# A change to a kernel

A Trainium2 kernel in raw Bass. Each change is traced through the code before it is run; then its result is given, and at the end why.

## The inputs

From the reference program:

~~~python
kernel_name = 'mk_pixart_resid_d2_seqx_r4_528a12'
~~~

The reference program's inputs, by name, type and shape:

~~~text
x: float32 [4, 512, 256]
ctx_1024: float32 [4, 64, 256]
condB_tau: float32 [4]
fside_BxS2_0: float32 [4, 64]
L0_xcond_Wq: float32 [256, 256]
L0_xcond_bq: float32 [256]
L0_xcond_Wk: float32 [256, 256]
L0_xcond_bk: float32 [256]
L0_xcond_Wv: float32 [256, 256]
L0_xcond_bv: float32 [256]
L0_xcond_Wo: float32 [256, 256]
L0_xcond_bo: float32 [256]
L0_ffn_W_r: float32 [256, 256]
L0_ffn_W_k: float32 [256, 256]
L0_ffn_W_v: float32 [256, 256]
L0_ffn_mu_r: float32 [256]
L0_ffn_mu_k: float32 [256]
L1_xcond_Wq: float32 [256, 256]
L1_xcond_bq: float32 [256]
L1_xcond_Wk: float32 [256, 256]
L1_xcond_bk: float32 [256]
L1_xcond_Wv: float32 [256, 256]
L1_xcond_bv: float32 [256]
L1_xcond_Wo: float32 [256, 256]
L1_xcond_bo: float32 [256]
L1_ffn_W1: float32 [8, 256, 1024]
L1_ffn_b1: float32 [8, 1024]
L1_ffn_W2: float32 [8, 1024, 256]
L1_ffn_b2: float32 [8, 256]
L1_ffn_Wr: float32 [256, 8]
L1_ffn_br: float32 [8]
~~~

## The kernel

This version passes the check below. Parts that the changes do not touch are left out, as marked.

~~~python
from contextlib import ExitStack
import concourse.bass as bass
from concourse import mybir
F32, BF16 = mybir.dt.float32, mybir.dt.bfloat16
I32, U32 = mybir.dt.int32, mybir.dt.uint32
ALU = mybir.AluOpType
ACT = mybir.ActivationFunctionType
AX_X = mybir.AxisListType.X
P = 128
B, L, S, D = 4, 512, 64, 256
H, E = 16, 16
C = D // P
JT = L // P
NT = B * JT
G = H // C
PAIRS = H // 2
VW = 2 * (E + 1)
X, FF = 8, 1024
KF = FF // P
EPS = 1e-5
REGION = B * L
SLOTS = (2 * B * L - X) // P + X
SPARE = SLOTS - 2 * B * L // P
ROWS = X * REGION + SPARE * P
RW = D + 4
W1ST, W2ND, FIRST, TOKEN = range(D, RW)
PAIR = 2
TILES = PAIR * JT
HALVES = JT // 2
ATT = PAIR * JT
# ... lines 31 to 42 left out
BQ, BK, MU_R, MU_K = (0, 4), (2, 6), 8, 10
COLS = 12
def order_of_stages():
    out = []
    def turns(k, g):
        return [("turn", k, g, h) for h in range(HALVES)]
    def norms(k, g):
        return [("norm", k, g, j) for j in range(JT)]
    def attention(l, start, between):
        first, last = l * ATT, (l + 1) * ATT - 1
# ... lines 53 to 58 stand in the diff
                out.extend([("scores", n + 1), ("shift", n + 1), ("exp", n + 1)])
            else:
                out.extend(between.get(-1, []))
# ... lines 62 to 78 stand in the diff
        if j:
# ... lines 80 to 89 stand in the diff
ADDED = {s: n for n, s in enumerate(x for x in ORDER if x[0] in ("project", "value"))}
class Signal:
    def __init__(self, sem, per):
        self.sem, self.per = sem, per
    def value(self, i, k):
        return i * self.per + k
def build(nc, x_in, ctx_in, tau_in, mats_in, cols_in, vecs_in, w1_in, w2_in, wr_in, out):
    routed = nc.dram_tensor("routed_rows", (ROWS, RW), F32, kind="Internal").ap()
    stack = ExitStack()
    with stack:
# ... lines 100 to 103 left out
        def sem(name):
            return stack.enter_context(nc.semaphore(name))
        def signal(name, per):
            return Signal(sem(name), per)
# ... lines 108 to 123 left out
        vbd = lent(2 * B * PAIRS, VW)
        keys = lent(2 * C, B * S)
# ... lines 126 to 130 left out
        xnT = lent(PAIR, C, L + 1)
# ... lines 132 to 135 left out
        xn = sb("xn", [P, TILES, RW])
# ... lines 137 to 147 left out
        cols = sb("cols", [P, COLS])
        omu = sb("omu", [P, 4])
        wr = sb("wr", [P, C, X])
        tau = sb("tau", [P, B])
# ... lines 152 to 161 left out
        r8 = sb("r8", [P, PAIR, 11, JT, X])
        r1 = sb("r1", [P, PAIR, 10, JT])
        ranks = sb("ranks", [P, PAIR, 2, JT, X])
        chosen = sb("chosen", [P, TILES, X], BF16)
# ... lines 166 to 168 left out
        token = sb("token", [P, NT])
        count = sb("count", [P, X])
        where_ = sb("where", [P, 2, TILES], U32)
# ... lines 172 to 175 left out
        xg = xn[:, 0, :]
# ... lines 177 to 181 left out
        slot_cols = sb("slot_cols", [P, SLOTS, RW - D])
        slot_w = sb("slot_w", [P, SLOTS, 3])
        slot_tok = sb("slot_tok", [P, 1], U32)
        iota_s = sb("iota_s", [P, SLOTS])
        ge = probs[:, 0:SLOTS * X].rearrange("p (s e) -> p s e", e=X)
        gen = probs[:, SLOTS * X:2 * SLOTS * X].rearrange("p (s e) -> p s e", e=X)
        tt = sb("tt", [P, 4, X])
        tti = sb("tti", [P, X], I32)
        st = sb("st", [P, 5, SLOTS])
        slot_row = sb("slot_row", [1, SLOTS], I32)
        slot_exp = sb("slot_exp", [1, SLOTS], I32)
        ps_t = [pb("ps_t0", 512), pb("ps_t1", 512)]
        ps_s = pb("ps_s", 1024)
        ps_p = pb("ps_p", 1024)
# ... lines 196 to 201 stand in the diff
        const_ready = sem("const_ready")
        const_step = sem("const_step")
        split_ready = sem("split_ready")
        pre_step = sem("pre_step")
        pre_mm = sem("pre_mm")
        pre_ev = sem("pre_ev")
        DVE_STEPS = 152
        dve_step = signal("dve_step", DVE_STEPS)
        pool_step = signal("pool_step", 24)
        mv_ready = signal("mv_ready", 24)
        rstd_ready = signal("rstd_ready", 24)
        xn_ready = signal("xn_ready", 32)
        turned = signal("turned", len(TURN))
        turn_read = signal("turn_read", len(TURN))
        q_done = signal("q_done", 2 * PAIR * C)
        q_out = signal("q_out", 2 * PAIR * C)
        kbd_ready = signal("kbd_ready", 2 * PAIR * C)
        s_done = signal("s_done", 2 * ATT * C)
        sub_done = signal("sub_done", 2 * ATT * C)
        exp_done = signal("exp_done", 2 * ATT * C)
        pt_done = signal("pt_done", 2 * ATT * C)
        pt_out = signal("pt_out", 2 * ATT * C)
        pv_done = signal("pv_done", 2 * ATT)
        on_done = signal("on_done", 2 * ATT)
# ... lines 226 to 232 stand in the diff
        rg_done = signal("rg_done", PAIR * 2)
        gate_done = signal("gate_done", PAIR * 2)
        val_done = signal("val_done", PAIR * JT)
        lsub_done = signal("lsub_done", PAIR)
        lexp_done = signal("lexp_done", PAIR)
        gap_done = signal("gap_done", PAIR)
        gexp_done = signal("gexp_done", PAIR)
        chosen_done = signal("chosen_done", PAIR)
        packed_done = signal("packed_done", PAIR)
        rows_free = [sem(f"rows_free{g}") for g in range(PAIR)]
        scattered = [signal(f"scattered{g}", 16 * 2 * JT) for g in range(PAIR)]
# ... lines 244 to 262 left out
        def mixed(w, g, c):
            return (qT, kbd)[w][:, g, c, :]
# ... lines 265 to 272 left out
        def load_expert(eng, e, done):
            at = e * EW
            eng.dma_start(experts[:, at:at + C * FF].rearrange("p (c f) -> p c f", c=C),
                          w1_in[e].rearrange("(c p) f -> p c f", p=P)).then_inc(done, 16)
            eng.dma_start(experts[:, at + C * FF:at + EW].rearrange("p (k d) -> p k d", k=KF),
                          w2_in[e].rearrange("(k p) d -> p k d", p=P)).then_inc(done, 16)
        block = stack.enter_context(nc.Block())
        @block.sync
        def _(sp):
            sp.dma_start(ctxT, ctx_in.rearrange("(c p) (b s) -> p c b s", p=P, b=B)).then_inc(ld_ctx, 16)
            src = mats_in.rearrange("m (c p) n -> p (m c) n", p=P)
            x_tiles = x_in.rearrange("(t p) d -> p t d", p=P)
            sp.dma_start(x[:, 0:TILES, :], x_tiles[:, 0:TILES, :]).then_inc(ld_x[0], 16)
            sp.dma_start(mats[:, 0:FIRST_MATS * C, :], src[:, 0:FIRST_MATS * C, :]).then_inc(ld_mats, 16)
            sp.dma_start(mats[:, FIRST_MATS * C:, :], src[:, FIRST_MATS * C:, :]).then_inc(ld_more, 16)
            sp.dma_start(x[:, TILES:NT, :], x_tiles[:, TILES:NT, :]).then_inc(ld_x[1], 16)
            sp.wait_ge(split_ready, 3)
            for i in range(3):
                sp.dma_start(rows3[i:i + 1, :].rearrange("o (p k) -> o p k", k=VECW), vpart[:, i, :]).then_inc(ld_rows3, 16)
            sp.wait_ge(const_ready, 1)
            sp.dma_start(routed.rearrange("(n p) k -> p n k", p=P),
                         empty[:, :].unsqueeze(1).to_broadcast([P, ROWS // P, RW])).then_inc(ld_fill, 16)
            for e in range(EARLY):
                load_expert(sp, e, ld_early)
            def write_out(i):
                sp.wait_ge(x_done.sem, x_done.value(i, x_done.per))
                sp.dma_start(out[0:B * L, :].rearrange("(t p) d -> p t d", p=P)[:, bass.ds(i * TILES, TILES), :],
                             x[:, bass.ds(i * TILES, TILES), :]).then_inc(xout, 16)
            with sp.Fori(0, B // PAIR - 1) as i:
                write_out(i)
                for g in range(PAIR):
                    sp.wait_ge(scattered[g].sem, scattered[g].value(i, scattered[g].per))
                    sp.sem_inc(rows_free[g], 1)
# ... lines 306 to 324 stand in the diff
            pool.memset(fill, 0.0).then_inc(const_step, 1)
            pool.wait_ge(const_step, 1)
            pool.iota(fill[:, TOKEN:TOKEN + 1], [[0, 1]], base=B * L, channel_multiplier=1,
                      allow_small_or_imprecise_dtypes=True).then_inc(const_ready, 1)
            pool.memset(ident[:, :], 0.0).then_inc(const_step, 1)
# ... lines 330 to 334 left out
            pool.memset(xnT[:, :, :, 0:1], 0.0).then_inc(const_ready, 1)
# ... lines 336 to 340 left out
            pool.affine_select(out=mask[:, :], in_=mask[:, :], compare_op=ALU.is_ge, fill=0.0, base=0,
                               pattern=[[-E, G]], channel_multiplier=1).then_inc(const_step, 1)
            pool.wait_ge(const_step, 6)
            pool.affine_select(out=mask[:, :], in_=mask[:, :], compare_op=ALU.is_ge, fill=0.0, base=E - 1,
                               pattern=[[E, G]], channel_multiplier=-1).then_inc(const_step, 1)
# ... lines 346 to 348 left out
            pool.iota(iota_s[:, :], [[1, SLOTS]], base=0, channel_multiplier=0, allow_small_or_imprecise_dtypes=True).then_inc(const_ready, 1)
            pool.iota(token[:, :], [[P, NT]], base=0, channel_multiplier=1, allow_small_or_imprecise_dtypes=True).then_inc(const_ready, 1)
# ... lines 351 to 353 left out
            for i in range(B // PAIR):
                at = slice(i * TILES, (i + 1) * TILES)
                pool.wait_ge(mv0_ready, (i + 1) * TILES)
                pool.tensor_scalar(rstd0[:, at], mv0[:, at, 1], EPS, None, ALU.add).then_inc(const_step, 1)
                pool.wait_ge(const_step, 8 + i)
                pool.tensor_tensor(rstd0[:, at], rstd0[:, at], halfneg[:, :].to_broadcast([P, TILES]), ALU.pow).then_inc(rstd0_ready, 1)
            pool.wait_ge(pre_ev, PRE_KEYS)
            with pool.Fori(0, B // PAIR) as i:
                def norm(k, g, j):
# ... lines 363 to 368 left out
                    pool.tensor_scalar(veps[:, t:t + 1], mv[:, t, 1:2], EPS, None, ALU.add).then_inc(pool_step.sem, 1)
                    pool.wait_ge(pool_step.sem, pool_step.value(i, n))
                    pool.tensor_tensor(rstd[:, t:t + 1], veps[:, t:t + 1], halfneg[:, :], ALU.pow).then_inc(rstd_ready.sem, 1)
                def block_diagonal_keys(l, g):
                    if l == 1:
                        pool.wait_ge(rg_done.sem, rg_done.value(i, 2 * (g + 1)))
                    for c in range(C):
                        pool.tensor_tensor(
                            kbd[:, g, c, :].rearrange("p (h s) -> p h s", h=G),
                            keys[:, l * C + c, bass.ds((i * PAIR + g) * S, S)].unsqueeze(1).to_broadcast([P, G, S]),
                            mask[:, :].unsqueeze(2).to_broadcast([P, G, S]), ALU.mult).then_inc(kbd_ready.sem, 1)
                def scatter(g, j):
                    if j == 0:
                        pool.wait_ge(packed_done.sem, packed_done.value(i, g + 1))
                        pool.sem_inc(passed, 1)
                        pool.wait_ge(ld_fill, 16)
                    t = g * JT + j
                    for k in range(2):
                        pool.indirect_dma_start(
                            out=routed, out_offset=bass.IndirectOffsetOnAxis(ap=where_[:, k, t:t + 1], axis=0),
                            in_=xn[:, t, :], in_offset=None).then_inc(scattered[g].sem, 16)
                stage_of({"norm": norm, "keys": block_diagonal_keys, "scatter": scatter})
            pool.wait_ge(xout, 16 * (B // PAIR + 1))
            with pool.Fori(0, SLOTS) as s:
                pool.wait_ge(tok_out, s + 1)
                pool.sem_inc(passed, 1)
                pool.indirect_dma_start(out=out, out_offset=bass.IndirectOffsetOnAxis(ap=slot_tok[:, 0:1], axis=0),
                                        in_=ysb[:, :], in_offset=None, compute_op=ALU.add).then_inc(added, 16)
                pool.wait_ge(added, 16 * s + 16)
                pool.sem_inc(ysb_free, 1)
        @block.scalar
        def _(act):
# ... lines 401 to 411 stand in the diff
                    act.activation(to, ps_t[n % 2][:, 0:width], ACT.Copy).then_inc(turn_read.sem, 1)
                def turn(k, g, h):
                    copy_turned(TURN["turn", k, g, h], xnT[:, g, :, 1 + 2 * h * P:1 + 2 * (h + 1) * P], 2 * D)
                def turn_out(n):
                    copy_turned(TURN["turn_out", n], oT[:, n % 2, :, :], D)
                def queries(l, g):
                    for c in range(C):
                        n = (PAIR * l + g) * C + c + 1
                        act.wait_ge(q_done.sem, q_done.value(i, n))
                        act.activation(qT[:, g, c, :], (ps_w, ps_o)[c][:, :], ACT.Identity,
                                       bias=cols[:, BQ[l] + c:BQ[l] + c + 1]).then_inc(q_out.sem, 1)
                def exp(n):
                    for c in range(C):
# ... lines 425 to 427 left out
                        act.activation(probs[:, c * 512:(c + 1) * 512], shifted[:, c * 512:(c + 1) * 512],
                                       ACT.Exp).then_inc(exp_done.sem, 1)
# ... lines 430 to 436 left out
                def before(g):
                    act.wait_ge(turn_read.sem, turn_read.value(i, TURN["turn", 1, g, HALVES - 1] + 1))
                    for w in range(2):
                        for c in range(C):
                            act.activation(mixed(w, g, c), xnT[:, g, c, 0:L], ACT.Copy,
                                           scale=omu[:, 2 * (1 - w) + c:2 * (1 - w) + c + 1]).then_inc(prev_done.sem, 1)
                def key(g):
# ... lines 444 to 450 stand in the diff
                        act.wait_ge(rg_done.sem, rg_done.value(i, g * 2 + half + 1))
                        act.activation(gate_of(g, half), ps_p[:, half * 512:(half + 1) * 512], ACT.Tanh,
# ... lines 453 to 463 stand in the diff
                          "before": before, "key": key, "gate": gate, "logits": logits, "choose": choose,
                          "ranks": ranked})
            def xgT_out(n_done):
                act.wait_ge(xt_done, n_done)
                act.activation(xgT, ps_t[0][:, 0:D].rearrange("p (c t) -> p c t", c=C), ACT.Copy).then_inc(xt_out, 1)
# ... lines 469 to 476 left out
            with act.Fori(0, SLOTS - 2) as s:
# ... lines 478 to 482 left out
            act.wait_ge(ht_done, SLOTS - 1)
            gelu(SLOTS - 1, 0)
            gelu(SLOTS - 1, 1)
        @block.tensor
        def _(pe):
# ... lines 488 to 503 left out
            for l in range(2):
                for b in range(B):
                    bank = (ps_w, ps_o)[m % 2]
                    pe.wait_ge(pre_ev, PRE_KEYS - B + B * m if m < 2 else PRE_KEYS + 2 * (m - 1))
                    for k in range(C):
                        pe.matmul(bank[:, 0:D], ctxT[:, k, b, :], mat(WV[l], k), start=(k == 0), stop=False)
                    pe.matmul(bank[:, 0:D], ones3, rows3[:, BV[l]:BV[l] + D], start=False, stop=True).then_inc(pre_mm, 1)
# ... lines 511 to 516 stand in the diff
                    if bank in frees:
                        signal_, n = frees[bank]
                        pe.wait_ge(signal_.sem, signal_.value(i, n))
                def turn_bank(n):
                    if n >= 2:
                        pe.wait_ge(turn_read.sem, turn_read.value(i, n - 1))
# ... lines 523 to 530 left out
                def turn(k, g, h):
                    pe.wait_ge(xn_ready.sem, xn_ready.value(i, k * TILES + g * JT + 2 * h + 2))
                    transposed(TURN["turn", k, g, h], [xn[:, g * JT + 2 * h + m, 0:D] for m in range(2)])
                def queries(l, g):
                    pe.wait_ge(turn_read.sem, turn_read.value(i, TURN["turn", 2 * l, g, HALVES - 1] + 1))
                    for c in range(C):
                        n = (PAIR * l + g) * C + c + 1
                        wait_free("wo"[c])
                        for k in range(C):
                            mm = pe.matmul((ps_w, ps_o)[c][:, :], mat(WQ[l], k)[:, c * P:(c + 1) * P],
                                           xnT[:, g, k, 1:L + 1], start=(k == 0), stop=(k == C - 1))
                        mm.then_inc(q_done.sem, 1)
                        frees["wo"[c]] = (q_out, n)
                def scores(n):
                    l, g, j = n // ATT, n % ATT // JT, n % JT
# ... lines 546 to 548 left out
                    if n == ATT:
                        pe.wait_ge(relu_done.sem, relu_done.value(i, PAIR * C))
                    for c in range(C):
# ... lines 552 to 555 left out
                        pe.matmul(ps_s[:, c * 512:(c + 1) * 512].rearrange("p (h s) -> p h s", h=G), quarter[:, :],
                                  rows3[:, bass.ds((i * PAIR + g) * S + DELTA, S)].unsqueeze(1).to_broadcast([3, G, S]),
                                  start=False, stop=True).then_inc(s_done.sem, 1)
                def turn_probs(n):
                    if n == ATT:
# ... lines 561 to 568 left out
                def values(n):
                    l, g = n // ATT, n % ATT // JT
                    wait_free("o")
                    for a in range(PAIRS):
                        if a % (PAIRS // C) == 0:
                            pe.wait_ge(pt_out.sem, pt_out.value(i, n * C + a // (PAIRS // C) + 1))
                        mm = pe.matmul(ps_o[:, a * VW:(a + 1) * VW], probsT[:, a, :],
                                       vbd[:, bass.ds((i * PAIR + g) * PAIRS + (l * B * PAIRS + a), 1), :].rearrange("p a w -> p (a w)"),
# ... lines 577 to 579 left out
                def turn_out(n):
                    pe.wait_ge(on_done.sem, on_done.value(i, n + 1))
                    transposed(TURN["turn_out", n], [onorm])
                def project(n):
                    l = n // ATT
                    pe.wait_ge(turn_read.sem, turn_read.value(i, TURN["turn_out", n] + 1))
                    wait_free("w")
                    for k in range(C):
                        pe.matmul(ps_w[:, 0:D], oT[:, n % 2, k, :], mat(WO[l], k), start=(k == 0), stop=False)
# ... lines 589 to 595 stand in the diff
                        pe.wait_ge(relu_done.sem, relu_done.value(i, g * C))
                    for c in range(C):
                        for k in range(C):
                            mm = pe.matmul(ps_s[:, c * L:(c + 1) * L], mat(FK, k)[:, c * P:(c + 1) * P], mixed(0, g, k),
# ... lines 600 to 606 stand in the diff
                        pe.wait_ge(gate_done.sem, gate_done.value(i, g * 2))
                    for j in range(JT):
                        for k in range(C):
                            mm = pe.matmul(ps_p[:, j * D:(j + 1) * D], mixed(1, g, k)[:, j * P:(j + 1) * P], mat(FR, k),
                                           start=(k == 0), stop=(k == C - 1))
                        if j % 2:
                            mm.then_inc(rg_done.sem, 1)
                def value(g, j):
                    if j == 0:
                        pe.wait_ge(kact_done.sem, kact_done.value(i, (g + 1) * C))
                    wait_free("wo"[j % 2])
                    for k in range(C):
                        mm = pe.matmul((ps_w, ps_o)[j % 2][:, 0:D], kact(g, k)[:, j * P:(j + 1) * P], mat(FV, k),
                                       start=(k == 0), stop=(k == C - 1))
                    mm.then_inc(val_done.sem, 1)
                    frees["wo"[j % 2]] = (x_done, ADDED["value", g, j] + 1)
                def logits(g):
                    n = TURN["logits", g]
                    bank = turn_bank(n)
                    pe.wait_ge(turn_read.sem, turn_read.value(i, TURN["turn", 3, g, HALVES - 1] + 1))
                    for t in range(JT):
                        to = bank[:, t * X:(t + 1) * X]
                        for k in range(C):
                            pe.matmul(to, xnT[:, g, k, 1 + t * P:1 + (t + 1) * P], wr[:, k, :], start=(k == 0), stop=False)
                        mm = pe.matmul(to, ones3, rows3[:, BR:BR + X], start=False, stop=True)
                    mm.then_inc(turned.sem, 1)
                def ranked(g):
                    bank = turn_bank(TURN["ranks", g])
                    pe.wait_ge(chosen_done.sem, chosen_done.value(i, g + 1))
                    picks = chosen[:, g * JT:(g + 1) * JT, :].rearrange("p t e -> p (t e)")
                    pe.matmul(bank[:, 0:JT * X], tri[:, :], picks, start=True, stop=True)
                    pe.matmul(bank[:, JT * X:2 * JT * X], ones[:, :], picks, start=True, stop=True).then_inc(turned.sem, 1)
                stage_of({"turn": turn, "queries": queries, "scores": scores, "turn_probs": turn_probs, "values": values,
# ... lines 640 to 669 left out
            first = expert_of(0)
# ... lines 671 to 686 left out
            with pe.Fori(0, EARLY - 1) as s:
                steady(s)
            pe.wait_ge(ld_late, 32 * (X - 1 - EARLY))
            with pe.Fori(EARLY - 1, X - 2) as s:
                steady(s)
            pe.wait_ge(ld_last, 32)
            with pe.Fori(X - 2, SLOTS - 2) as s:
                steady(s)
            nxt = expert_of(SLOTS - 1)
            pe.wait_ge(gelu_done, 2 * SLOTS - 3)
            pe.wait_ge(xt_out, SLOTS)
            hidden(nxt, 0)
            pe.wait_ge(gelu_done, 2 * SLOTS - 2)
            hidden_transposed()
            hidden(nxt, 1)
            own = expert_of(SLOTS - 2)
            pe.wait_ge(ht_out, 2 * SLOTS - 2)
            pe.wait_ge(ps_y_free, SLOTS - 1)
            result(own)
            pe.wait_ge(gelu_done, 2 * SLOTS)
            hidden_transposed()
            own = expert_of(SLOTS - 1)
            pe.wait_ge(ht_out, 2 * SLOTS)
            pe.wait_ge(ps_y_free, SLOTS)
# ... lines 711 to 725 stand in the diff
            dve.tensor_copy(vpart[:, 1, :], vres[:, 0, :]).then_inc(split_ready, 1)
# ... lines 727 to 733 stand in the diff
                done[0] += TILES
# ... lines 735 to 744 stand in the diff
                    dve.wait_ge(pre_mm, n + 1)
                    for b in range(B):
                        dve.tensor_scalar(keys[:, l * C + c, b * S:(b + 1) * S], (ps_w, ps_o)[n % 2][:, b * S:(b + 1) * S],
                                          cols[:, BK[l] + c:BK[l] + c + 1], tau[:, b:b + 1], ALU.add, ALU.mult).then_inc(pre_ev, 1)
                    n += 1
            for l in range(2):
                for b in range(B):
                    dve.wait_ge(pre_mm, n + 1)
                    for q in range(2):
                        half = slice(q * S, (q + 1) * S)
                        at = (l * B + b) * PAIRS
                        to = vbd[half, at:at + PAIRS, q * (E + 1):q * (E + 1) + E]
# ... lines 757 to 762 stand in the diff
            dve.wait_ge(const_ready, 11)
            dve.wait_ge(rstd0_ready, B // PAIR)
            links = [0]
            def mark(ins):
                links[0] += 1
                ins.then_inc(dve_step.sem, 1)
                return links[0]
            def link(b, ins):
                n = mark(ins)
                dve.wait_ge(dve_step.sem, dve_step.value(b, n))
            with dve.Fori(0, B // PAIR) as i:
                links[0] = 0
                def tile_of(t):
                    return x[:, bass.ds(i * TILES + t, 1), :].rearrange("p t d -> p (t d)")
                def statistics(t):
                    dve.sem_inc(passed, 1)
                    link(i, dve.bn_stats(fstat[:, t, :], tile_of(t)))
                    dve.sem_inc(passed, 1)
                    dve.bn_aggr(mv[:, t, :], fstat[:, t, :]).then_inc(mv_ready.sem, 1)
                def norm(k, g, j):
                    t = g * JT + j
                    if k == 0:
                        dve.wait_ge(rows_free[g], i + 1)
                        mean, scale = mv0[:, bass.ds(i * TILES + t, 1), 0], rstd0[:, bass.ds(i * TILES + t, 1)]
                    else:
                        n = (k - 1) * TILES + t + 1
# ... lines 789 to 791 left out
                    dve.tensor_scalar(xn[:, t, 0:D], tile_of(t), mean, scale, ALU.subtract, ALU.mult).then_inc(xn_ready.sem, 1)
                def shift(n):
                    for c in range(C):
# ... lines 795 to 797 left out
                        link(i, dve.tensor_reduce(top, scores, AX_X, ALU.max))
                        if n:
                            dve.wait_ge(exp_done.sem, exp_done.value(i, (n - 1) * C + c + 1))
                        dve.tensor_tensor(shifted[:, c * 512:(c + 1) * 512].rearrange("p (h s) -> p h s", h=G), scores,
                                          top.unsqueeze(2).to_broadcast([P, G, S]), ALU.subtract).then_inc(sub_done.sem, 1)
                def values(n):
                    dve.wait_ge(pv_done.sem, pv_done.value(i, n + 1))
                    sums = ps_o[:, 0:PAIRS * VW].rearrange("p (h w) -> p h w", h=H)
                    link(i, dve.reciprocal(rsum[:, :], sums[:, :, E]))
                    dve.tensor_tensor(onorm[:, :].rearrange("p (h e) -> p h e", h=H), sums[:, :, 0:E],
                                      rsum[:, :].unsqueeze(2).to_broadcast([P, H, E]), ALU.mult).then_inc(on_done.sem, 1)
                def project(n):
                    t = n % ATT
                    dve.wait_ge(pr_done.sem, pr_done.value(i, n + 1))
# ... lines 812 to 824 stand in the diff
                        dve.tensor_tensor(kact(g, c), kact(g, c), kact(g, c), ALU.mult).then_inc(kact_done.sem, 1)
                def value(g, j):
                    t = g * JT + j
                    dve.wait_ge(val_done.sem, val_done.value(i, t + 1))
                    dve.wait_ge(gate_done.sem, gate_done.value(i, g * 2 + j // 2 + 1))
                    link(i, dve.scalar_tensor_tensor(out=gated, in0=gate_of(g, j // 2)[:, j % 2 * D:(j % 2 + 1) * D], scalar=1.0,
                                                     in1=(ps_w, ps_o)[j % 2][:, 0:D], op0=ALU.add, op1=ALU.mult))
                    dve.scalar_tensor_tensor(out=tile_of(t), in0=gated, scalar=0.5, in1=tile_of(t),
                                             op0=ALU.mult, op1=ALU.add).then_inc(x_done.sem, 1)
                    dve.wait_ge(x_done.sem, x_done.value(i, ADDED["value", g, j] + 1))
                    statistics(t)
                def spread(a):
                    return a.unsqueeze(2).to_broadcast([P, JT, X])
                def along(a):
                    return a.unsqueeze(1).to_broadcast([P, JT, X])
                def pick(g, p, top, first, hot, t1, t2):
                    link(i, dve.tensor_reduce(r1[:, g, top], r8[:, g, p], AX_X, ALU.max))
                    link(i, dve.tensor_tensor(r8[:, g, t1], r8[:, g, p], spread(r1[:, g, top]), ALU.is_equal))
                    link(i, dve.scalar_tensor_tensor(out=r8[:, g, t2], in0=r8[:, g, t1], scalar=float(-X),
# ... lines 844 to 871 stand in the diff
                        mark(dve.tensor_tensor(r8[:, g, 8, t], ranks[:, g, 0, t], count[:, :], ALU.add))
                        link(i, dve.tensor_tensor(count[:, :], ranks[:, g, 1, t], count[:, :], ALU.add))
                    link(i, dve.tensor_tensor(r8[:, g, 9], r8[:, g, 8], along(region[:, :]), ALU.add))
                    for k in range(2):
                        link(i, dve.tensor_tensor(r8[:, g, 4 + k], r8[:, g, 9], r8[:, g, 3 + 4 * k], ALU.mult))
                        link(i, dve.tensor_reduce(r1[:, g, 3 + k], r8[:, g, 4 + k], AX_X, ALU.add))
                        link(i, dve.tensor_copy(where_[:, k, g * JT:(g + 1) * JT], r1[:, g, 3 + k]))
                    dve.sem_inc(packed_done.sem, 1)
                stage_of({"norm": norm, "shift": shift, "values": values, "project": project,
                          "mix": mix, "key": key, "value": value, "choose": choose, "places": places})
                assert links[0] == DVE_STEPS, links[0]
            done[0] = 0
            def tstep(ins):
                done[0] += 1
                ins.then_inc(tab_step, 1)
                dve.wait_ge(tab_step, done[0])
            def over_slots(a):
                return a.unsqueeze(1).to_broadcast([P, SLOTS, X])
            tstep(dve.tensor_scalar(tt[:, 0, :], count[:, :], float(P - 1), None, ALU.add))
# ... lines 891 to 895 left out
            tstep(dve.tensor_tensor_scan(tt[:, 3, :], tt[:, 2, :], tt[:, 1, :], 0.0, ALU.mult, ALU.add))
            tstep(dve.tensor_tensor(ge, iota_s[:, :].unsqueeze(2).to_broadcast([P, SLOTS, X]),
                                    over_slots(tt[:, 3, :]), ALU.is_ge))
            tstep(dve.tensor_reduce(st[:, 0, :], ge, AX_X, ALU.add))
            tstep(dve.tensor_tensor(gen, ge, over_slots(tt[:, 1, :]), ALU.mult))
            tstep(dve.tensor_reduce(st[:, 1, :], gen, AX_X, ALU.add))
            tstep(dve.tensor_tensor(st[:, 2, :], iota_s[:, :], st[:, 1, :], ALU.subtract))
            tstep(dve.scalar_tensor_tensor(out=st[:, 3, :], in0=st[:, 0, :], scalar=float(REGION // P), in1=st[:, 2, :],
                                           op0=ALU.mult, op1=ALU.add))
            tstep(dve.tensor_scalar(st[:, 4, :], st[:, 0, :], float(X - 1), None, ALU.min))
            dve.tensor_scalar(slot_row[:, :], st[0:1, 3, :], float(P), None, ALU.mult).then_inc(tables, 1)
# ... lines 907 to 922 left out
            def weigh(s):
                dve.wait_ge(wi_out, s + 1)
                expert = st[:, 4, bass.ds(s, 1)]
                for k, (col, test) in enumerate([(0, ALU.is_equal), (1, ALU.not_equal)]):
                    dve.tensor_scalar(column(slot_w, s, k), column(slot_cols, s, FIRST - D), expert,
                                      column(slot_cols, s, col), test, ALU.mult).then_inc(tab_step, 1)
                dve.wait_ge(tab_step, SLOT_STEPS * s + (TABS + 2))
                dve.tensor_tensor(column(slot_w, s, 2), column(slot_w, s, 0), column(slot_w, s, 1), ALU.add).then_inc(tab_step, 1)
                dve.wait_ge(ysb_free, s + 1)
                dve.tensor_copy(slot_tok[:, :], column(slot_cols, s, TOKEN - D)).then_inc(tab_step, 1)
                dve.wait_ge(tab_step, SLOT_STEPS * s + (TABS + 4))
                dve.wait_ge(y_done, s + 1)
                dve.tensor_scalar(ysb[:, :], ps_w[:, 0:D], column(slot_w, s, 2), None, ALU.mult).then_inc(ps_y_free, 1)
# ... lines 936 to 946 left out
def kernel(**inputs):
# ... lines 948 to 958 left out
    cols = np.ascontiguousarray(np.concatenate([get(n).reshape(C, P) for n in by_col]).T)
# ... lines 960 to 967 left out
    args = [nc.dram_tensor(n, a.shape, mybir.dt.from_np(a.dtype), kind="ExternalInput").ap() for n, a in arrays.items()]
    args.append(nc.dram_tensor("out_x", (B * L + P, D), F32, kind="ExternalOutput").ap())
# ... lines 970 to 972 left out
~~~

## The check

Each version is built for the chip and then run in the instruction-level simulator with its race detector on. The run must end, and the outputs must be finite and agree with the reference within bounds. A version can fail by a data race, a semaphore race, a deadlock, NaN or inf, wrong values, a read of memory that it has not written, or a refusal by the build. The simulator fills memory that was never written with NaN and refuses most reads of bytes that still belong to an earlier tile. The race detector takes semaphore waits and drains, with what follows from them, as order. Queue order serves between TensorE's matmuls and transposes, except in the row-tile case below; on another engine it does not order a compute instruction's write after an earlier compute instruction's read, whatever the distance. It also counts as data races, when nothing orders them, two engines on one PSUM bank and 32-partition quadrant, reads included; two matmuls from different row tiles of one tiling mode into one bank and quadrant; and two Pool instructions in which different Q7 cores both read or both write the same 16 partitions, the cores being counted from each operand's start partition. A wait on an engine's compute instruction covers its earlier compute instructions. Most reads of SBUF or PSUM bytes last written under another tensor's name are refused, padding included.

## Change 1, to the kernel above

~~~diff
--- before.py
+++ after.py
@@ -53,6 +53,8 @@
         out.extend([("scores", first), ("shift", first), ("exp", first)] + start)
         for n in range(first, last + 1):
             out.append(("turn_probs", n))
+            if n > first + 1:
+                out.append(("norm", 2 * l + 1, (n - 2 - first) // JT, (n - 2 - first) % JT))
             if n > first:
                 out.append(("turn_out", n - 1))
             if n < last:
@@ -62,17 +64,15 @@
             out.append(("values", n))
             if n > first:
                 out.append(("project", n - 1))
-            if n > first + 1:
-                out.append(("norm", 2 * l + 1, (n - 2 - first) // JT, (n - 2 - first) % JT))
             out.extend(between.get(n - first, []))
         out.extend([("turn_out", last)] + between.get(ATT, []) + [("project", last)])
         out.extend(("norm", 2 * l + 1, PAIR - 1, j) for j in (JT - 2, JT - 1))
     out.extend(norms(0, 0) + turns(0, 0) + [("queries", 0, 0), ("keys", 0, 0), ("keys", 0, 1)] + norms(0, 1))
     attention(0, turns(0, 1) + [("queries", 0, 1)],
-              {JT: [("turn", 1, 0, 0)], JT + 1: [("turn", 1, 0, 1), ("before", 0)], JT + 2: [("mix", 0)],
+              {JT: [("turn", 1, 0, 0)], JT + 1: [("turn", 1, 0, 1), ("before", 0)], JT + 2: [("mix", 0, 0)], JT + 3: [("mix", 0, 1)],
                -1: [("key", 0)], ATT: [("gate", 0)]})
-    out.extend([("value", 0, 0), ("value", 0, 1)] + turns(1, 1) + [("before", 1), ("value", 0, 2), ("value", 0, 3), ("mix", 1)])
-    out.extend(norms(2, 0) + turns(2, 0) + [("key", 1), ("keys", 1, 0), ("queries", 1, 0), ("gate", 1)])
+    out.extend([("value", 0, 0), ("value", 0, 1)] + turns(1, 1) + [("before", 1), ("mix", 1, 0), ("value", 0, 2), ("value", 0, 3)])
+    out.extend([("mix", 1, 1)] + norms(2, 0) + turns(2, 0) + [("key", 1), ("keys", 1, 0), ("queries", 1, 0), ("gate", 1)])
     fill = []
     for j in range(JT):
         fill.append(("value", 1, j))
@@ -80,10 +80,11 @@
             fill.append(("norm", 2, 1, j - 1))
     fill.append(("norm", 2, 1, JT - 1))
     attention(1, fill, {0: [("keys", 1, 1), ("turn", 2, 1, 0)], 1: [("turn", 2, 1, 1), ("queries", 1, 1)],
-                        JT: [("turn", 3, 0, 0)], JT + 1: [("turn", 3, 0, 1), ("logits", 0)], JT + 2: [("choose", 0)],
-                        -1: [("ranks", 0)], ATT: [("places", 0)]})
-    out.extend(turns(3, 1) + [("logits", 1)] + [("scatter", 0, j) for j in range(JT)])
-    out.extend([("choose", 1), ("ranks", 1), ("places", 1)] + [("scatter", 1, j) for j in range(JT)])
+                        JT: [("turn", 3, 0, 0)], JT + 1: [("turn", 3, 0, 1), ("logits", 0), ("choose", 0, 0)],
+                        JT + 2: [("choose", 0, 1)], JT + 3: [("choose", 0, 2)], ATT: [("ranks", 0), ("choose", 0, 3)]})
+    out.extend(turns(3, 1) + [("places", 0), ("logits", 1)] + [("scatter", 0, j) for j in range(JT)])
+    out.extend([("choose", 1, part) for part in range(3)] + [("ranks", 1), ("choose", 1, 3), ("places", 1)])
+    out.extend(("scatter", 1, j) for j in range(JT))
     return out
 ORDER = order_of_stages()
 TURN = {s: n for n, s in enumerate(x for x in ORDER if x[0] in ("turn", "turn_out", "logits", "ranks"))}
@@ -196,6 +197,7 @@
         ps_o = pb("ps_o", 512)
         ps_w = pb("ps_w", 512)
         ld_ctx, ld_mats, ld_more, ld_small, ld_vecs = (sem(n) for n in ("ld_ctx", "ld_mats", "ld_more", "ld_small", "ld_vecs"))
+        ld_wr = sem("ld_wr")
         ld_x = [sem(f"ld_x{i}") for i in range(B // PAIR)]
         ld_rows3, ld_fill, ld_early, ld_late, ld_last = (sem(n) for n in ("ld_rows3", "ld_fill", "ld_early", "ld_late", "ld_last"))
         mv0_ready, rstd0_ready = sem("mv0_ready"), sem("rstd0_ready")
@@ -226,7 +228,8 @@
         pr_done = signal("pr_done", 2 * ATT)
         x_done = signal("x_done", len(ADDED))
         prev_done = signal("prev_done", PAIR * 2 * C)
-        mix_done = signal("mix_done", PAIR * 2 * C)
+        mixk_done = signal("mixk_done", PAIR * C)
+        mixr_done = signal("mixr_done", PAIR * C)
         key_done = signal("key_done", PAIR * C)
         relu_done = signal("relu_done", PAIR * C)
         kact_done = signal("kact_done", PAIR * C)
@@ -306,19 +309,21 @@
             write_out(B // PAIR - 1)
             for e in range(EARLY, X - 1):
                 load_expert(sp, e, ld_late)
-            sp.wait_ge(packed_done.sem, B // PAIR * packed_done.per)
-            load_expert(sp, X - 1, ld_last)
             sp.wait_ge(tables, 2)
             for done_ in scattered:
                 sp.wait_ge(done_.sem, B // PAIR * done_.per)
             def load_slot(s):
                 row = sp.value_load(slot_row[0:1, bass.ds(s, 1)], min_val=0, max_val=ROWS - P)
                 sp.dma_start(xg, routed[bass.ds(row, P), :]).then_inc(xg_loaded, 16)
-            load_slot(0)
-            with sp.Fori(1, SLOTS) as s:
+            def load_next_slot(s):
                 sp.wait_ge(xt_done, s)
                 sp.wait_ge(wi_out, s)
                 load_slot(s)
+            load_slot(0)
+            load_next_slot(1)
+            load_expert(sp, X - 1, ld_last)
+            with sp.Fori(2, SLOTS) as s:
+                load_next_slot(s)
         @block.gpsimd
         def _(pool):
             fill = empty[:, :]
@@ -401,11 +406,11 @@
             act.dma_start(vecs[:, :], vecs_in.rearrange("(p k) -> p k", k=VECW)).then_inc(ld_vecs, 16)
             act.dma_start(cols[:, :], cols_in).then_inc(ld_small, 16)
             act.dma_start(tau[:, :], tau_in.rearrange("(o b) -> o b", o=1).partition_broadcast(P).rearrange("p o b -> p (o b)")).then_inc(ld_small, 16)
-            act.dma_start(wr[:, :, :], wr_in.rearrange("(c p) e -> p c e", p=P)).then_inc(ld_small, 16)
+            act.dma_start(wr[:, :, :], wr_in.rearrange("(c p) e -> p c e", p=P)).then_inc(ld_wr, 16)
             act.wait_ge(const_ready, 1)
             act.dma_start(out[B * L:B * L + P, :], empty[:, 0:D]).then_inc(xout, 16)
-            act.wait_ge(ld_small, 48)
-            act.wait_ge(pre_step, 1)
+            act.wait_ge(ld_small, 32)
+            act.wait_ge(pre_step, 2 + 2 + TILES + 1)
             with act.Fori(0, B // PAIR) as i:
                 def copy_turned(n, to, width):
                     act.wait_ge(turned.sem, turned.value(i, n + 1))
@@ -444,7 +449,8 @@
                     for c in range(C):
                         act.wait_ge(key_done.sem, key_done.value(i, g * C + c + 1))
                         if c == 0:
-                            act.wait_ge(mix_done.sem, mix_done.value(i, (g + 1) * 2 * C))
+                            act.wait_ge(mixk_done.sem, mixk_done.value(i, (g + 1) * C))
+                            act.wait_ge(mixr_done.sem, mixr_done.value(i, (g + 1) * C))
                         act.activation(kact(g, c), ps_s[:, c * L:(c + 1) * L], ACT.Relu).then_inc(relu_done.sem, 1)
                 def gate(g):
                     for half in range(2):
@@ -453,11 +459,13 @@
                                        scale=0.5).then_inc(gate_done.sem, 1)
                 def logits(g):
                     copy_turned(TURN["logits", g], r8[:, g, 10].rearrange("p t e -> p (t e)"), JT * X)
-                def choose(g):
-                    act.wait_ge(lsub_done.sem, lsub_done.value(i, g + 1))
-                    act.activation(r8[:, g, 1], r8[:, g, 0], ACT.Exp).then_inc(lexp_done.sem, 1)
-                    act.wait_ge(gap_done.sem, gap_done.value(i, g + 1))
-                    act.activation(r1[:, g, 7], r1[:, g, 6], ACT.Exp).then_inc(gexp_done.sem, 1)
+                def choose(g, part):
+                    if part == 0:
+                        act.wait_ge(lsub_done.sem, lsub_done.value(i, g + 1))
+                        act.activation(r8[:, g, 1], r8[:, g, 0], ACT.Exp).then_inc(lexp_done.sem, 1)
+                    elif part == 2:
+                        act.wait_ge(gap_done.sem, gap_done.value(i, g + 1))
+                        act.activation(r1[:, g, 7], r1[:, g, 6], ACT.Exp).then_inc(gexp_done.sem, 1)
                 def ranked(g):
                     copy_turned(TURN["ranks", g], ranks[:, g].rearrange("p a t e -> p (a t e)"), 2 * JT * X)
                 stage_of({"turn": turn, "turn_out": turn_out, "queries": queries, "exp": exp, "turn_probs": turn_probs,
@@ -511,6 +519,7 @@
                     m += 1
             pe.wait_ge(pre_ev, PRE_KEYS + PRE_VALS)
             pe.wait_ge(ld_more, 16)
+            pe.wait_ge(ld_wr, 16)
             with pe.Fori(0, B // PAIR) as i:
                 frees = {}
                 def wait_free(bank):
@@ -589,7 +598,7 @@
                     pe.matmul(ps_w[:, 0:D], ones3, rows3[:, BO[l]:BO[l] + D], start=False, stop=True).then_inc(pr_done.sem, 1)
                     frees["w"] = (x_done, ADDED["project", n] + 1)
                 def key(g):
-                    pe.wait_ge(mix_done.sem, mix_done.value(i, g * 2 * C + C))
+                    pe.wait_ge(mixk_done.sem, mixk_done.value(i, (g + 1) * C))
                     if g == 0:
                         pe.wait_ge(sub_done.sem, sub_done.value(i, ATT * C))
                     else:
@@ -600,7 +609,7 @@
                                            start=(k == 0), stop=(k == C - 1))
                         mm.then_inc(key_done.sem, 1)
                 def gate(g):
-                    pe.wait_ge(mix_done.sem, mix_done.value(i, (g + 1) * 2 * C))
+                    pe.wait_ge(mixr_done.sem, mixr_done.value(i, (g + 1) * C))
                     if g == 0:
                         pe.wait_ge(pt_out.sem, pt_out.value(i, ATT * C))
                     else:
@@ -711,15 +720,15 @@
             result(own)
         @block.vector
         def _(dve):
-            dve.wait_ge(ld_vecs, 16)
             done = [0]
             def step(ins):
                 done[0] += 1
                 ins.then_inc(pre_step, 1)
                 dve.wait_ge(pre_step, done[0])
-            dve.wait_ge(ld_small, 48)
-            step(dve.tensor_scalar(omu[:, :], cols[:, MU_R:MU_R + 4], -1.0, 1.0, ALU.mult, ALU.add))
-            step(dve.tensor_scalar(tau[:, :], tau[:, :], 1.0 / E ** 0.5, None, ALU.mult))
+            dve.memset(vbd[:, :, :], 0.0).then_inc(pre_step, 1)
+            dve.memset(count[:, :], 0.0).then_inc(pre_step, 1)
+            done[0] += 2
+            dve.wait_ge(ld_vecs, 16)
             dve.tensor_copy(vpart[:, 0, :], vecs[:, :]).then_inc(split_ready, 1)
             dve.wait_ge(split_ready, 1)
             step(dve.tensor_tensor(vres[:, 0, :], vecs[:, :], vpart[:, 0, :], ALU.subtract))
@@ -727,7 +736,7 @@
             dve.wait_ge(split_ready, 2)
             step(dve.tensor_tensor(vres[:, 1, :], vres[:, 0, :], vpart[:, 1, :], ALU.subtract))
             dve.tensor_copy(vpart[:, 2, :], vres[:, 1, :]).then_inc(split_ready, 1)
-            for i in range(B // PAIR):
+            def statistics_of(i):
                 dve.wait_ge(ld_x[i], 16)
                 for t in range(i * TILES, (i + 1) * TILES):
                     dve.bn_stats(fstat0[:, t, :], x[:, t, :]).then_inc(pre_step, 1)
@@ -735,10 +744,10 @@
                 dve.wait_ge(pre_step, done[0])
                 for t in range(i * TILES, (i + 1) * TILES):
                     dve.bn_aggr(mv0[:, t, :], fstat0[:, t, :]).then_inc(mv0_ready, 1)
-            dve.memset(vbd[:, :, :], 0.0).then_inc(pre_step, 1)
-            dve.memset(count[:, :], 0.0).then_inc(pre_step, 1)
-            done[0] += 2
-            dve.wait_ge(pre_step, done[0])
+            statistics_of(0)
+            dve.wait_ge(ld_small, 32)
+            step(dve.tensor_scalar(omu[:, :], cols[:, MU_R:MU_R + 4], -1.0, 1.0, ALU.mult, ALU.add))
+            step(dve.tensor_scalar(tau[:, :], tau[:, :], 1.0 / E ** 0.5, None, ALU.mult))
             n = 0
             for l in range(2):
                 for c in range(C):
@@ -757,6 +766,8 @@
                         frm = (ps_w, ps_o)[n % 2][half, 0:D].rearrange("s (a q d) -> s a q d", q=2, d=E)[:, :, q, :]
                         dve.tensor_copy(to, frm).then_inc(pre_ev, 1)
                     n += 1
+            for i in range(1, B // PAIR):
+                statistics_of(i)
             for q in range(2):
                 col = q * (E + 1) + E
                 step(dve.memset(vbd[q * S:(q + 1) * S, :, col:col + 1], 1.0))
@@ -812,13 +823,13 @@
                     dve.tensor_tensor(tile_of(t), tile_of(t), ps_w[:, 0:D], ALU.add).then_inc(x_done.sem, 1)
                     dve.wait_ge(x_done.sem, x_done.value(i, ADDED["project", n] + 1))
                     statistics(t)
-                def mix(g):
-                    for w in range(2):
-                        for c in range(C):
-                            dve.wait_ge(prev_done.sem, prev_done.value(i, (g * 2 + w) * C + c + 1))
-                            mu = (MU_K, MU_R)[w] + c
-                            dve.scalar_tensor_tensor(out=mixed(w, g, c), in0=xnT[:, g, c, 1:L + 1], scalar=cols[:, mu:mu + 1],
-                                                     in1=mixed(w, g, c), op0=ALU.mult, op1=ALU.add).then_inc(mix_done.sem, 1)
+                def mix(g, w):
+                    for c in range(C):
+                        dve.wait_ge(prev_done.sem, prev_done.value(i, (g * 2 + w) * C + c + 1))
+                        mu = (MU_K, MU_R)[w] + c
+                        dve.scalar_tensor_tensor(out=mixed(w, g, c), in0=xnT[:, g, c, 1:L + 1], scalar=cols[:, mu:mu + 1],
+                                                 in1=mixed(w, g, c), op0=ALU.mult, op1=ALU.add).then_inc(
+                                                     (mixk_done, mixr_done)[w].sem, 1)
                 def key(g):
                     for c in range(C):
                         dve.wait_ge(relu_done.sem, relu_done.value(i, g * C + c + 1))
@@ -844,28 +855,32 @@
                                                      in1=along(iota8[:, :]), op0=ALU.mult, op1=ALU.add))
                     link(i, dve.tensor_reduce(r1[:, g, first], r8[:, g, t2], AX_X, ALU.min))
                     link(i, dve.tensor_tensor(r8[:, g, hot], along(iota8m[:, :]), spread(r1[:, g, first]), ALU.is_equal))
-                def choose(g):
+                def choose(g, part):
                     mine = slice(g * JT, (g + 1) * JT)
-                    dve.wait_ge(turn_read.sem, turn_read.value(i, TURN["logits", g] + 1))
-                    link(i, dve.tensor_reduce(r1[:, g, 0], r8[:, g, 10], AX_X, ALU.max))
-                    dve.tensor_tensor(r8[:, g, 0], r8[:, g, 10], spread(r1[:, g, 0]), ALU.subtract).then_inc(lsub_done.sem, 1)
-                    dve.wait_ge(lexp_done.sem, lexp_done.value(i, g + 1))
-                    link(i, dve.tensor_reduce(r1[:, g, 1], r8[:, g, 1], AX_X, ALU.add))
-                    link(i, dve.reciprocal(r1[:, g, 2], r1[:, g, 1]))
-                    link(i, dve.tensor_tensor(r8[:, g, 2], r8[:, g, 1], spread(r1[:, g, 2]), ALU.mult))
-                    pick(g, 2, 3, 4, 3, 4, 5)
-                    link(i, dve.scalar_tensor_tensor(out=r8[:, g, 6], in0=r8[:, g, 3], scalar=-2.0, in1=r8[:, g, 2],
-                                                     op0=ALU.mult, op1=ALU.add))
-                    pick(g, 6, 5, 8, 7, 4, 5)
-                    dve.tensor_tensor(chosen[:, mine, :], r8[:, g, 3], r8[:, g, 7], ALU.add).then_inc(chosen_done.sem, 1)
-                    dve.tensor_tensor(r1[:, g, 6], r1[:, g, 5], r1[:, g, 3], ALU.subtract).then_inc(gap_done.sem, 1)
-                    dve.wait_ge(gexp_done.sem, gexp_done.value(i, g + 1))
-                    link(i, dve.tensor_scalar(r1[:, g, 8], r1[:, g, 7], 1.0, None, ALU.add))
-                    link(i, dve.reciprocal(r1[:, g, 9], r1[:, g, 8]))
-                    mark(dve.tensor_copy(xn[:, mine, W1ST], r1[:, g, 9]))
-                    mark(dve.tensor_tensor(xn[:, mine, W2ND], r1[:, g, 9], r1[:, g, 7], ALU.mult))
-                    mark(dve.tensor_scalar(xn[:, mine, FIRST], r1[:, g, 4], float(X), None, ALU.add))
-                    mark(dve.tensor_copy(xn[:, mine, TOKEN], token[:, bass.ds(i * TILES + g * JT, JT)]))
+                    if part == 0:
+                        dve.wait_ge(turn_read.sem, turn_read.value(i, TURN["logits", g] + 1))
+                        link(i, dve.tensor_reduce(r1[:, g, 0], r8[:, g, 10], AX_X, ALU.max))
+                        dve.tensor_tensor(r8[:, g, 0], r8[:, g, 10], spread(r1[:, g, 0]), ALU.subtract).then_inc(lsub_done.sem, 1)
+                    elif part == 1:
+                        dve.wait_ge(lexp_done.sem, lexp_done.value(i, g + 1))
+                        link(i, dve.tensor_reduce(r1[:, g, 1], r8[:, g, 1], AX_X, ALU.add))
+                        link(i, dve.reciprocal(r1[:, g, 2], r1[:, g, 1]))
+                        link(i, dve.tensor_tensor(r8[:, g, 2], r8[:, g, 1], spread(r1[:, g, 2]), ALU.mult))
+                        pick(g, 2, 3, 4, 3, 4, 5)
+                        link(i, dve.scalar_tensor_tensor(out=r8[:, g, 6], in0=r8[:, g, 3], scalar=-2.0, in1=r8[:, g, 2],
+                                                         op0=ALU.mult, op1=ALU.add))
+                    elif part == 2:
+                        pick(g, 6, 5, 8, 7, 4, 5)
+                        dve.tensor_tensor(chosen[:, mine, :], r8[:, g, 3], r8[:, g, 7], ALU.add).then_inc(chosen_done.sem, 1)
+                        dve.tensor_tensor(r1[:, g, 6], r1[:, g, 5], r1[:, g, 3], ALU.subtract).then_inc(gap_done.sem, 1)
+                    else:
+                        mark(dve.tensor_scalar(xn[:, mine, FIRST], r1[:, g, 4], float(X), None, ALU.add))
+                        mark(dve.tensor_copy(xn[:, mine, TOKEN], token[:, bass.ds(i * TILES + g * JT, JT)]))
+                        dve.wait_ge(gexp_done.sem, gexp_done.value(i, g + 1))
+                        link(i, dve.tensor_scalar(r1[:, g, 8], r1[:, g, 7], 1.0, None, ALU.add))
+                        link(i, dve.reciprocal(r1[:, g, 9], r1[:, g, 8]))
+                        mark(dve.tensor_copy(xn[:, mine, W1ST], r1[:, g, 9]))
+                        mark(dve.tensor_tensor(xn[:, mine, W2ND], r1[:, g, 9], r1[:, g, 7], ALU.mult))
                 def places(g):
                     dve.wait_ge(turn_read.sem, turn_read.value(i, TURN["ranks", g] + 1))
                     for t in range(JT):
~~~

### Trace

1. The diff hunk by hunk, in its order.
 - `order_of_stages`, loop: `norm(2l+1, …)` moves from after `project(n-1)` to just after `turn_probs(n)`; touches `xn`, `rstd`.
 - Attention 0 between-map: `mix` splits into `("mix",0,0)` at JT+2 and `("mix",0,1)` at JT+3; the tail gets `("mix",1,0)` and `("mix",1,1)`.
 - Attention 1 map: `choose` splits into four parts; `ranks` moves from -1 to ATT; `places(0)` goes after `turns(3,1)`.
 - New semaphore `ld_wr`; `ld_small` expected at 32; `mix_done` becomes `mixk_done` and `mixr_done`, per = PAIR*C = 4.
 - SP: the `packed_done` wait goes; the last expert load goes after `load_next_slot(1)`.
 - ACT: waits `ld_small` 32 and `pre_step` 2+2+TILES+1; `key` waits both mix signals; `choose` has parts 0 and 2.
 - PE: `ld_wr` wait; `key` waits `mixk_done`, `gate` waits `mixr_done`.
 - DVE: memsets of `vbd` and `count` first, the `omu`/`tau` steps after `statistics_of(0)`, the second statistics after the value copies; split `mix` and `choose`.

2. Does the new `pre_step` number mean that `omu` is ready? DVE increments: two memsets give 2, the two `vres` steps give 3 and 4, eight `bn_stats` (TILES = 2*4 = 8) give 12, `omu` 13, `tau` 14. ACT waits for 5+8 = 13, which is `omu`. All increments come from DVE, and `step` waits at 3 and 4, which also covers the memsets. `cols` and `tau` arrive by two DMAs on `ld_small`, and both waits ask for the full 32. The count fits.

3. Is the early `vbd` memset ordered before the copies into `vbd`? The wait for `pre_step` 3 in the first `vres` step covers it, well before `dve.tensor_copy(to, frm)`. `count` is covered too. Other tenants of the lent region are in lines left out.

4. Who reads `wr`? Among the printed lines, only PE's `logits`, which now follows `pe.wait_ge(ld_wr, 16)`. `statistics_of(1)` increments `mv0_ready` from 9 to 16. Pool waits for 8, then 16, and no DVE wait printed before that point needs Pool's `rstd0`; DVE waits `rstd0_ready` only after the statistics. No cycle there.

5. SP's last expert. The removed wait is `packed_done` at B//PAIR*per. The load now sits behind `tables` 2, both `scattered` totals, `xt_done` 1 and `wi_out` 1. `tables` is incremented by DVE after its whole stage loop, hence after the `packed_done` increments, so the removed order still follows. Could PE need `ld_last` before `xt_done` 1? PE waits for it only before trips X-2 and on, while slot 0's rows are transposed at the start. That closes it.

6. The moved `norm`. At n = first+2 it takes tile 0, whose `project(0)` was emitted in iteration first+1. At n = first+5 it takes tile 3, ahead of `turn(1,0,1)` in that iteration's between list. The last trip, n = first+7, takes tile 5. The tail keeps tiles 6 and 7. The sequence of norm stages is unchanged. The waits at lines 789 to 791 are left out.

7. Now the positions of `mix` in attention 0. Here `first` = 0, ATT = 8, `last` = 7, JT = 4. Keys are 4, 5, 6 (JT+2, `mix(0,0)`), 7 (JT+3, `mix(0,1)`), -1 (`key(0)`) and 8 (`gate(0)`). The `-1` list is emitted in the `else` of `if n < last:`, thus at n = 7, before `out.append(("values", n))`. `out.extend(between.get(n - first, []))` for n = 7 stands at the end of the same iteration. So ORDER for n = 7 reads: turn_probs(7), norm(1,1,1), turn_out(6), key(0), values(7), project(6), mix(0,1). The second mix half therefore follows `key(0)`. Before the change all of `mix(0)` stood at n = 6, ahead of `key(0)`.

8. What does each engine do in `key(0)`? On the first trip, i = 0:
 - PE waits `mixk_done` 2. `mix(0,0)` at n = 6 gives that, after `before(0)` at n = 5. PE can issue the key matmuls and increment `key_done`.
 - ACT waits `key_done` 1, then at c == 0 `mixk_done` 2, then `act.wait_ge(mixr_done.sem, mixr_done.value(i, (g + 1) * C))`, which is 2. Only then does it issue Relu with `.then_inc(relu_done.sem, 1)`.
 - DVE's `key(0)` opens with `dve.wait_ge(relu_done.sem, relu_done.value(i, g * C + c + 1))`, which is 1.
 `mixr_done` is incremented only in DVE's `mix(g, 1)`. No earlier `mix(·,1)` exists on trip 0, so the value is 0.

9. Could DVE reach `mix(0,1)` before its `key(0)`? The DVE dictionary maps both `"mix"` and `"key"`, and each engine's program follows the one list. The Trainium skill's PSUM page states that the VectorE queue is strict FIFO, and the DVE program emits the `relu_done` wait first. So DVE stands at `relu_done` 1, ACT at `mixr_done` 2, and the instructions that would raise `mixr_done` stand behind DVE's wait. No other engine increments either signal. The cycle is closed: DVE waits for ACT, and ACT waits for DVE.

10. Is g = 1 the same? `mix(1,1)` comes before `norms(2,0)` and `key(1)`, so that half is ordered rightly. `choose(0,2)` at JT+3 needs its `logits` at JT+1, and `ranks(0)` now stands at ATT ahead of `choose(0,3)`. In that last part DVE waits `gexp_done`, which ACT raises in part 2 from `gap_done`, already incremented. The `choose` split closes; `mix(0,1)` was not given the matching move past key -1.

11. Anything met earlier? Setup and iterations 0 to 6 showed no unordered access in the printed lines: the `mix` halves use separate buffers, `qT` for w = 0 and `kbd` for w = 1, and each waits for its own `prev_done`. The `choose` reordering lies after the stuck point.

12. Weighing: the cycle in step 9 depends on no timing and is met on the first trip of the main loop, at n = 7 of attention 0. Every schedule stops there with DVE and ACT waiting on each other. The forecast is a deadlock.

Verdict before the run: it deadlocks (chance of passing: 2 in 100).

### Result

The version deadlocked.

~~~text
DeadlockException: Deadlock detected!
simulate(): machine quiescent with 8 timeline(s) still parked — deadlock:
  Core 0: ACT waits for DVE, DVE waits for ACT.
  The program has branches, so an instruction said to be still to come may never run.
  Core 0: ACT is stuck at I-760 (Activation, kernel.py:454): mixr_done (Sem142) is 0 and must be >= 2. DVE I-3980 (TensorScalarPtr, kernel.py:830) would add 1, but comes 14 instructions after I-3954, where DVE is stuck; 3 more instructions would add to it.
  Core 0: DVE is stuck at I-3954 (TensorTensor, kernel.py:836): relu_done (Sem144) is 0 and must be >= 1. ACT I-760 (Activation, kernel.py:454) would add 1, but ACT is stuck at it; 3 more instructions would add to it.
  Core 0: SP is stuck at I-77 (DMACopy, kernel.py:302): x_done (Sem139) is 6 and must be >= 24. DVE I-3724 (TensorTensor, kernel.py:823) adds 1 on each pass of its loop, and DVE is stuck in that loop at I-3954; 23 more instructions would add to it.
  Core 0: PE is stuck at I-1784 (EventSemaphore, just before kernel.py:538): on_done (Sem137) is 7 and must be >= 8. DVE I-3696 (TensorTensor, kernel.py:818) adds 1 on each pass of its loop, and DVE is stuck in that loop at I-3954; 15 more instructions would add to it.
  Core 0: PL is stuck at I-279 (EventSemaphore, just before kernel.py:374): mv_ready (Sem123) is 6 and must be >= 7. DVE I-3736 (BNStatsAggregate, kernel.py:792) adds 1 on each pass of its loop, and DVE is stuck in that loo
~~~

## Trying a fix

Step 9 found this cycle: ACT parks at line 454 with mixr_done 0 of 2, DVE at line 836 with relu_done 0 of 1, fourteen instructions before I-3980. The repair must put mix(0, 1) ahead of key(0), keeping ACT's wait; the -1 list does both.

~~~diff
--- before.py
+++ after.py
@@ -70,6 +70,6 @@
     out.extend(norms(0, 0) + turns(0, 0) + [("queries", 0, 0), ("keys", 0, 0), ("keys", 0, 1)] + norms(0, 1))
     attention(0, turns(0, 1) + [("queries", 0, 1)],
-              {JT: [("turn", 1, 0, 0)], JT + 1: [("turn", 1, 0, 1), ("before", 0)], JT + 2: [("mix", 0, 0)], JT + 3: [("mix", 0, 1)],
-               -1: [("key", 0)], ATT: [("gate", 0)]})
+              {JT: [("turn", 1, 0, 0)], JT + 1: [("turn", 1, 0, 1), ("before", 0)], JT + 2: [("mix", 0, 0)],
+               -1: [("mix", 0, 1), ("key", 0)], ATT: [("gate", 0)]})
     out.extend([("value", 0, 0), ("value", 0, 1)] + turns(1, 1) + [("before", 1), ("mix", 1, 0), ("value", 0, 2), ("value", 0, 3)])
     out.extend([("mix", 1, 1)] + norms(2, 0) + turns(2, 0) + [("key", 1), ("keys", 1, 0), ("queries", 1, 0), ("gate", 1)])
~~~

At n = 7 DVE now issues mix(0, 1) before its relu_done wait. It needs only prev_done from before(0) at n = 5, so mixr_done reaches 2 and ACT's Relu can start. The split stays, and every per-trip count is unchanged, DVE_STEPS included. The remaining risk is a fault that the deadlock hid: the moved norm stages rest on left-out waits, and the choose, ranks and last-expert changes were never reached. Chance of passing: 85 in 100.

The patched version passed the check.

The run confirms that the cycle is gone and that no hidden fault shows in the simulator; the patched version was not run on a chip. The patch cures the fault and keeps the split, but gives up the place of `("mix", 0, 1)` behind `values(7)` and `project(6)`. Moving `("key", 0)` behind it in the `JT + 3` list would break the cycle too; that was not run. The unreached hunks were not tested alone. The try's demand that ACT's wait on `mixr_done` be kept rests on the left-out lines that define `kact`; the printed lines do not show which bytes the Relu writes.

## Why change 1 failed

Each engine runs its instructions in list order: the code builds that order, and the PSUM page of the Trainium skill calls the VectorE and ScalarE queues strict FIFO. Before the change the whole `("mix", 0)` at JT + 2 came ahead of `key(0)`. A chip would hang too: the debugging page lists an unsatisfiable set of semaphore waits as a cause of hangs. A chip was not run.

The trace in hindsight. Steps 7 to 9 decided the case, and they hold. `x_done` 6 fits step 7, since `project(6)` follows `key(0)`.

Step 5 rests on left-out lines for "slot 0's rows are transposed at the start". Step 3 leaves the lent region's other tenants open and step 6 the waits in `norm`. The deadlocked run ended before the slot loop; the patched version keeps the early `vbd` memset, the moved `norm` and the SP load order, and it passes the simulator. The trace named no second fault, and the passing run showed none.

To carry over. When a stage in a shared order list is split into parts, compare each part's new place with every stage that waits on its semaphore, counting special keys such as -1 where the builder emits them within an iteration, and follow the waits on each in-order engine.
